# A change to a kernel

A Trainium2 kernel in raw Bass. Each change is traced through the code before it is run; then its result is given, and at the end why.

## The inputs

From the reference program:

~~~python
kernel_name = 'mk_adaln_attn_ffn_d1_seqx_r8_8a01f5'
~~~

The reference program's inputs, by name, type and shape:

~~~text
x: float32 [64, 32, 512]
itok_B_0_15: int32 [64]
itok_B_0_7: int32 [64]
L0_cond_weights: float32 [16, 32, 32]
L0_attn_Wq: float32 [512, 512]
L0_attn_Wk: float32 [128, 512]
L0_attn_Wv: float32 [128, 512]
L0_attn_Wo: float32 [512, 512]
L0_cond2_W: float32 [512, 512]
L0_cond2_Wr: float32 [8, 512]
L0_cond2_A: float32 [8, 16, 512]
L0_cond2_B: float32 [8, 512, 16]
L0_ffn_W: float32 [512, 512]
L0_ffn_bias: float32 [512]
L0_ffn_A: float32 [16, 16, 512]
L0_ffn_Bf: float32 [16, 512, 16]
L0_ffn_coeffs: float32 [16]
L0_ffn_scales: float32 [16]
~~~

## The kernel

This version passes the check below. Parts that the changes do not touch are left out, as marked.

~~~python
from contextlib import ExitStack
import concourse.bass as bass
from concourse import mybir
import numpy as np
P = 128
NSEQ, S, D = 64, 32, 512
SEQ_PER_TILE = P // S
TILES = NSEQ // SEQ_PER_TILE
PAIRS = TILES // 2
SLOTS = 2 * SEQ_PER_TILE
HKV, REP, HD = 8, 4, 16
C = D // P
QKV = D + 2 * HKV * HD
# ... lines 14 to 16 left out
FW = ROUT + D
HALF = FW // 2
OUT_A = HALF - ROUT
LANG_BIAS = 5.0
SCALING = 2.0
MASKED = -1.0e30
CHOOSE_STEPS, GATE_STEPS = 7, 11
F32 = mybir.dt.float32
F32R = mybir.dt.float32r
I32 = mybir.dt.int32
# ... lines 27 to 30 left out
K_COS, K_SIN, K_MASK, K_IOTA, K_GROUP, K_ID = np.cumsum([0, HD, HD, S, E2, HKV]).tolist()
# ... lines 32 to 35 left out
LOOP_FROM, LOOP_TO = 2, PAIRS - 2
def program(nc, x, xT, cond, lang, wcond, wqkv, wo, w2b2, a2r, wf, afbf, cs, bias, consts, out):
# ... lines 38 to 41 left out
    with ctx:
        def sb(name, shape, dt=F32):
            return ctx.enter_context(nc.sbuf_tensor(name, shape, dt))
# ... lines 45 to 54 left out
        iota = const[:, K_IOTA:K_IOTA + E2]
# ... lines 56 to 65 left out
        wfull_hi, wfull_lo = pair_of("wfull", [P, C, D])
# ... lines 67 to 72 left out
        fw_hi, fw_lo = pair_of("fw", [P, C, FW])
# ... lines 74 to 78 left out
        rope_sin = sb("rope_sin", [P, 5, P])
        qk = sb("qk", [P, 5, P])
        vst = sb("vst", [P, 2, P])
        QT_hi, QT_lo = pair_of("QT", [P, 2, SEQ_PER_TILE, REP, S])
        kT_hi = sb("kT_hi", [P, 2, P], F32R)
        kT_lo = sb("kT_lo", [P, 2, P])
        Kbd_hi, Kbd_lo = pair_of("Kbd", [P, 2, HKV, P])
        Vbd = sb("Vbd", [P, 2, SEQ_PER_TILE, 2, 64])
        v_dram = nc.dram_tensor("v_scratch", [2, P, P], F32).ap()
        att = sb("att", [P, 4, HKV, S])
        rowmax = sb("rowmax", [P, 2, HKV])
        rowsum = sb("rowsum", [P, 2, HKV])
        rowinv = sb("rowinv", [P, 2, HKV])
        PTs = wqkv_raw[:, 0, 0:4 * P].rearrange("p (a h n) -> p a h n", a=2, h=2)
        oT_hi, oT_lo = pair_of("oT", [P, REP, 2, SEQ_PER_TILE, S])
# ... lines 94 to 102 stand in the diff
        idx8 = sb("idx8", [P, E2], U32)
        idxf = sb("idxf", [P, 2])
        gs = sb("gs", [P, 8])
        first = sb("first", [P, E2])
        second = sb("second", [P, E2])
        gates = sb("gates", [P, E2])
        gh = sb("gh", [P, E2 * R2])
        ghT_hi, ghT_lo = pair_of("ghT", [P, P])
        b_mix = pb("b_mix", [P, 512])
        b_qkv = pb("b_qkv", [P, 1024])
        b_out0 = pb("b_out0", [P, 512])
        b_out1 = pb("b_out1", [P, 512])
        b_s = pb("b_s", [P, 512])
# ... lines 116 to 133 stand in the diff
        w_in = [sem(f"w_in{t}") for t in range(2)]
# ... lines 135 to 146 stand in the diff
        block = ctx.enter_context(nc.Block())
        @block.sync
        def _(sp):
            sp.dma_start(cond_sb[0:1, :], cond.rearrange("(a n) -> a n", a=1)).then_inc(sm["cond_in"], 16)
            sp.dma_start(const[:, :], consts).then_inc(sm["const_in"], 16)
            sp.wait_ge(sm["cond_in"], 16)
            sp.wait_ge(sm["zeroed"], 1)
            def settled():
                sp.wait_ge(sm["cond_in"], 16)
            def load_tokens(n, t):
                settled()
                sp.dma_start(xt[:, t, :], x_t[2 * n + t]).then_inc(x_in[t], 16)
# ... lines 159 to 164 left out
            def spread_v(k, t):
                if k == 0 and t == 0:
                    sp.wait_ge(sm["zeroed"], 2)
                src = v_dram[t].rearrange("(k b) (h g d) -> k (b h) g d", b=SEQ_PER_TILE, h=2, g=4)
                for g in range(4):
                    dst = Vbd[S * g:S * g + S, t, :, :, HD * g:HD * g + HD]
                    sp.dma_start(dst.rearrange("p b h d -> p (b h) d"), src[:, :, g, :]).then_inc(v_in[t], 16)
            def passed():
                sp.sem_inc(sm["sp_passed"], 1)
            def v_to_dram(n, k, t):
                sp.wait_ge(sm["v_out"], 2 * n + t + 1)
                if k > 0:
                    passed()
                    sp.wait_ge(v_in[t], 64 * n)
                sp.dma_start(v_dram[t].rearrange("(k b) c -> b k c", b=SEQ_PER_TILE),
                             vst[:, t, :]).then_inc(v_scr[t], 16)
            def body(i, k):
                if pair(k + 2):
                    if k > -2:
                        sp.wait_ge(sm["mixed"], 2 * (i + 1) + 1)
                    load_tokens(i + 2, 0)
# ... lines 186 to 192 stand in the diff
                    sp.dma_start(ids[:, :], lang[i - 1]).then_inc(sm["ids_in"], 16)
                if pair(k):
                    sp.wait_ge(v_scr[1], 16 * (i + 1))
                    if k > 0:
                        passed()
                        sp.wait_ge(sm["pv"], 8 * i)
                    spread_v(k, 1)
                if pair(k - 2):
                    sp.wait_ge(sm["y_sb"], 2 * (2 * (i - 2) + 2))
                    settled()
                    sp.dma_start(out_t[2 * (i - 2) + 1], y[:, 1, :]).then_inc(stored[1], 16)
                if pair(k + 1):
                    v_to_dram(i + 1, k + 1, 0)
                if pair(k + 2):
                    if k > -2:
                        sp.wait_ge(sm["mixed"], 2 * (i + 1) + 2)
                        load_tokens(i + 2, 1)
                    load_mixing(i + 2, 1)
                if pair(k):
                    if k == 0:
                        sp.wait_ge(sm["wfull_l"], C)
                    if k > 0:
                        sp.wait_ge(sm["x1_sum"], 2 * (i - 1) + 2)
                    settled()
                    sp.dma_start(xres[:, :, :], xT_p[:, :, bass.ds(i * (2 * P), 2 * P)]).then_inc(sm["xres_in"], 16)
                if pair(k + 1):
                    sp.wait_ge(v_scr[0], 16 * (i + 2))
                    if k >= 0:
                        passed()
                        sp.wait_ge(sm["pv"], 8 * i + 4)
                    spread_v(k + 1, 0)
                    v_to_dram(i + 1, k + 1, 1)
                if pair(k - 1):
                    sp.wait_ge(sm["y_sb"], 2 * (2 * (i - 1) + 1))
                    settled()
# ... lines 228 to 234 stand in the diff
        @block.gpsimd
        def _(pool):
# ... lines 237 to 244 left out
            def normalise(i, s):
                pool.wait_ge(sm["inverted"], 8 * i + s + 1)
                r = rowinv[:, s % 2, :].unsqueeze(2).broadcast_to([P, HKV, S])
                nc.gpsimd.tensor_tensor(att[:, s % 4], att[:, s % 4], r, ALU.mult).then_inc(sm["normed"], 1)
# ... lines 249 to 252 left out
            def k_blocks_low(n, t, h):
# ... lines 254 to 257 left out
                nc.gpsimd.tensor_tensor(Kbd_lo[:, t, heads, :], kT_lo[:, t, :].unsqueeze(1).broadcast_to(shape),
                                        group[:, heads].unsqueeze(2).broadcast_to(shape),
                                        ALU.mult).then_inc(sm["kbd_l"], 1)
            def x1_low(p, h):
                pool.wait_ge(sm["x1_h"], 2 * p + h + 1)
# ... lines 263 to 270 left out
            def body(i, k):
                for s in range(SLOTS):
# ... lines 273 to 286 left out
                    if (k, s) == (-1, 7):
                        for c in range(C // 2, C):
                            pool.wait_ge(sm["w2b2_h"], c + 1)
                            subtract(w2b2_lo[:, c, :], w2b2_raw[:, c, :], w2b2_hi[:, c, :], sm["w2b2_l"])
                        for c in range(C):
# ... lines 292 to 295 left out
                    if s == 3 and pair(k - 1) and k < PAIRS - 1:
                        x1_low(i - 1, 0)
                    if s == 3 and pair(k - 1) and k < PAIRS - 1:
                        x1_low(i - 1, 1)
                    if k == 0 and s == A2R_SLOT:
                        pool.wait_ge(sm["a2r_h"], 1)
                        subtract(fw_lo[:, :, 0:ROUT], a2r_sb[:, :, :], fw_hi[:, :, 0:ROUT], sm["a2r_l"])
# ... lines 303 to 308 stand in the diff
                act.dma_start(wqkv_raw[:, c, :], wqkv[:, c, :]).then_inc(wqkv_in[c], 16)
            for c in range(C):
                act.wait_ge(wqkv_in[c], 16)
                nc.scalar.copy(wqkv_hi[:, c, :], wqkv_raw[:, c, :]).then_inc(sm["wqkv_h"], 1)
            for dst, src in ((afbf_sb[:, :, :], afbf), (cw[:, 0:2, :], cs)):
                act.dma_start(dst, src).then_inc(sm["update_in"], 16)
            def load_later_weights():
                act.dma_start(wfull[:, :, :], wf).then_inc(sm["wf_in"], 16)
                act.wait_ge(sm["wqkv_l"], C)
# ... lines 318 to 322 left out
            def mix_high(n, t):
                act.wait_ge(sm["mixed"], 2 * n + t + 1)
                nc.scalar.copy(hT_hi[:, t].rearrange("p c n -> p (c n)"), b_mix[:, :]).then_inc(sm["hT_h"], 1)
            def value_copy(n, k, t):
# ... lines 327 to 329 left out
                nc.scalar.copy(vst[:, t, :], b_qkv[:, D + P:D + 2 * P]).then_inc(sm["v_out"], 1)
            def q_high(n, t):
                act.wait_ge(sm["qT"], 2 * n + t + 1)
                src = b_qkv[:, 0:D].rearrange("p (r b s) -> p b r s", r=REP, b=SEQ_PER_TILE)
                nc.scalar.copy(QT_hi[:, t], src).then_inc(sm["qT_h"], 1)
            def k_high(n, t):
                act.wait_ge(sm["kT"], 2 * n + t + 1)
                for g in range(HKV):
                    nc.scalar.activation(Kbd_hi[:, t, g, :], b_qkv[:, D:D + P], ACT.Identity, scale=group[:, g:g + 1])
                nc.scalar.copy(kT_hi[:, t, :], b_qkv[:, D:D + P]).then_inc(sm["kT_h"], 1)
            def probs_T_copy(i, k, s):
                act.wait_ge(sm["pT"], 8 * i + s + 1)
                if k > 0 or s >= 2:
                    act.wait_ge(sm["pv"], 8 * i + s - 1)
                nc.scalar.copy(PTs[:, s % 2].rearrange("p h n -> p (h n)"), b_pt[:, 0:2 * P]).then_inc(sm["pT_sb"], 1)
# ... lines 345 to 347 left out
                                     scale=float(HD) ** -0.5).then_inc(sm["expd"], 1)
            def o_high(i, t):
# ... lines 350 to 358 stand in the diff
            def gh_high(p, k, t):
                act.wait_ge(sm["ghT"], 2 * p + t + 1)
                nc.scalar.copy(ghT_hi[:, :], gated_columns(k, t)).then_inc(sm["ghT_h"], 1)
            def full_high(m):
                act.wait_ge(sm["wfull_sb"], m + 1)
                nc.scalar.copy(wfull_hi[:, m, :], wfull[:, m, :]).then_inc(sm["wfull_h"], 1)
            def fused_high(m):
                act.wait_ge(sm["fused_sb"], 2 * m + 2 if m < C else 2 * C + 1)
                dst = fw_hi[:, m, ROUT:FW] if m < C else bc_hi[:, :]
                nc.scalar.copy(dst, fused[:, m % 2, :]).then_inc(sm["fused_h"], 1)
            def body(i, k):
                for s in range(SLOTS):
                    if s == 6 and pair(k + 1):
# ... lines 372 to 378 stand in the diff
                            probs_T_copy(i - 1, k - 1, SLOTS - 2 + s)
                    elif pair(k):
                        probs_T_copy(i, k, s - 2)
# ... lines 382 to 385 left out
                    if s == 1 and pair(k - 2):
                        gh_high(i - 2, k - 2, 1)
                    if s == 2 and k == -1:
                        mix_high(0, 1)
# ... lines 390 to 396 stand in the diff
                        exps(i, 0)
                    if s == 1 and pair(k - 1):
# ... lines 399 to 413 stand in the diff
                    if (k, s) == (-1, 6):
                        for c in range(C // 2, C):
# ... lines 416 to 422 stand in the diff
                    if s == 7 and k == -1:
                        k_high(i + 1, 1)
# ... lines 425 to 428 left out
                    if k == -1 and s == 4:
                        act.wait_ge(sm["w2_in"], 16)
                        for c in range(C):
                            nc.scalar.copy(w2b2_hi[:, c, :], w2b2_raw[:, c, :]).then_inc(sm["w2b2_h"], 1)
                        act.wait_ge(sm["wo_in"], 16)
                        for c in range(C // 2):
                            nc.scalar.copy(wo_hi[:, c, :], wo_raw[:, c, :]).then_inc(sm["wo_h"], 1)
# ... lines 436 to 438 left out
                    if k == 0 and s == A2R_SLOT:
                        act.wait_ge(sm["a2r_in"], 16)
                        nc.scalar.copy(fw_hi[:, :, 0:ROUT], a2r_sb[:, :, :]).then_inc(sm["a2r_h"], 1)
# ... lines 442 to 447 stand in the diff
                nc.vector.tensor_tensor(dst, full, high.bitcast(F32), ALU.subtract).then_inc(signal, 1)
            def mix_low(n, t):
                dve.wait_ge(sm["hT_h"], 2 * n + t + 1)
                low(hT_lo[:, t].rearrange("p c n -> p (c n)"), b_mix[:, :],
                    hT_hi[:, t].rearrange("p c n -> p (c n)"), sm["hT_l"])
            def rope_products(n, k, t):
# ... lines 454 to 460 left out
                q = b_qkv[:, 0:D + P].rearrange("p (h d) -> p h d", d=HD)
# ... lines 462 to 464 left out
                nc.vector.tensor_tensor(c_out, q, cos.unsqueeze(1).broadcast_to([P, heads, HD]),
                                        ALU.mult).then_inc(sm["rope_terms"], 1)
                for lo, hi in ((0, half), (half, 0)):
                    nc.vector.tensor_tensor(s_out[:, :, lo:lo + half], q[:, :, hi:hi + half],
                                            sin[:, lo:lo + half].unsqueeze(1).broadcast_to([P, heads, half]),
                                            ALU.mult).then_inc(sm["rope_terms"], 1)
# ... lines 471 to 488 left out
            def row_sums(i, s):
                dve.wait_ge(sm["expd"], 8 * i + s + 1)
                nc.vector.tensor_reduce(rowsum[:, s % 2, :], att[:, s % 4], AX.X, ALU.add).then_inc(sm["summed"], 1)
                dve.wait_ge(sm["summed"], 8 * i + s + 1)
                nc.vector.reciprocal(rowinv[:, s % 2, :], rowsum[:, s % 2, :]).then_inc(sm["inverted"], 1)
            def o_low(i, t):
                dve.wait_ge(sm["oT_h"], 2 * i + t + 1)
                src = b_o[:, :].rearrange("p (b r s) -> p r b s", b=SEQ_PER_TILE, r=REP)
                low(oT_lo[:, :, t], src, oT_hi[:, :, t], sm["oT_l"])
            def add_residual(p, k, h):
# ... lines 499 to 510 stand in the diff
                    done[0] = done[0] + 1
                    instruction.then_inc(sm["gate_steps"], 1)
                def step(instruction):
                    count(instruction)
                    dve.wait_ge(sm["gate_steps"], done[0])
                return count, step
# ... lines 517 to 524 stand in the diff
                step(nc.vector.max(top8[:, :], logits[:, :]))
                count(nc.vector.tensor_tensor(gs[:, 0:1], top8[:, 1:2], top8[:, 0:1], ALU.subtract))
                step(nc.vector.max_index(idx8[:, :], top8[:, :], logits[:, :]))
                step(nc.vector.tensor_copy(idxf[:, :], idx8[:, 0:2]))
                count(nc.vector.tensor_scalar(first[:, :], iota, idxf[:, 0:1], None, ALU.is_equal))
            def weigh_experts(p, k, t):
                low_bank = output_banks(k, t)[0]
                count, step = gate_counters(GATE_STEPS * (2 * p + t) + CHOOSE_STEPS)
                dve.wait_ge(sm["gate_exp"], 2 * p + t + 1)
                count(nc.vector.tensor_scalar(gs[:, 2:3], gs[:, 1:2], 1.0 / SCALING, 1.0 / SCALING, ALU.mult, ALU.add))
                step(nc.vector.tensor_scalar(second[:, :], iota, idxf[:, 1:2], gs[:, 1:2], ALU.is_equal, ALU.mult))
                count(nc.vector.reciprocal(gs[:, 3:4], gs[:, 2:3]))
                step(nc.vector.tensor_tensor(gates[:, :], first[:, :], second[:, :], ALU.add))
                nc.vector.scalar_tensor_tensor(out=gh[:, :].rearrange("p (e r) -> p e r", e=E2),
                                               in0=low_bank[:, 0:E2 * R2].rearrange("p (e r) -> p e r", e=E2),
                                               scalar=gs[:, 3:4], in1=gates[:, :].unsqueeze(2).broadcast_to([P, E2, R2]),
                                               op0=ALU.mult, op1=ALU.mult).then_inc(sm["gated"], 1)
            def gh_low(p, k, t):
                dve.wait_ge(sm["ghT_h"], 2 * p + t + 1)
                low(ghT_lo[:, :], gated_columns(k, t), ghT_hi[:, :], sm["ghT_l"])
            def finish(p, k, t):
                if k == 0 and t == 0:
                    dve.wait_ge(sm["bias_in"], 16)
                dve.wait_ge(sm["fin2"], 2 * p + t + 1)
                dve.wait_ge(stored[t], 16 * (p + 1))
                banks = output_banks(k, t)
                nc.vector.tensor_tensor(y[:, t, 0:OUT_A], banks[0][:, ROUT:HALF], bias_sb[:, 0:OUT_A],
                                        ALU.add).then_inc(sm["y_sb"], 1)
                nc.vector.tensor_tensor(y[:, t, OUT_A:D], banks[1][:, 0:HALF], bias_sb[:, OUT_A:D],
                                        ALU.add).then_inc(sm["y_sb"], 1)
            def full_weight(m):
                dve.wait_ge(sm["wprod"], m + 1)
                nc.vector.tensor_tensor(wfull[:, m, :], b_out[m % 2][:, :], wfull[:, m, :],
                                        ALU.add).then_inc(sm["wfull_sb"], 1)
            def full_low(m):
                dve.wait_ge(sm["wfull_h"], m + 1)
                low(wfull_lo[:, m, :], wfull[:, m, :], wfull_hi[:, m, :], sm["wfull_l"])
            def fused_weight(m):
                dve.wait_ge(sm["wprod"], C + m + 1)
                if m >= 2:
                    dve.wait_ge(sm["fused_l"], m - 1)
                nc.vector.tensor_copy(fused[:, m % 2, :], b_out[m % 2][:, :]).then_inc(sm["fused_sb"], 1)
                if m < C:
                    dve.wait_ge(sm["fused_sb"], 2 * m + 1)
                    block_m = fused[:, m % 2, P * m:P * m + P]
# ... lines 570 to 576 stand in the diff
                    if s == 0 and pair(k - 1):
                        row_sums(i - 1, SLOTS - 1)
                    if s == 0 and k > 0 and pair(k + 1):
                        mix_low(i + 1, 1)
                    if s == 1 and pair(k - 2):
                        gh_low(i - 2, k - 2, 1)
                    if s == 6 and pair(k):
                        row_sums(i, s - 1)
# ... lines 585 to 590 left out
                    if s not in (0, 6) and pair(k):
                        row_sums(i, s - 1)
                    if s == 1 and pair(k - 1):
                        o_low(i - 1, 1)
                    if s == 2 and pair(k + 1):
                        rope_products(i + 1, k + 1, 0)
                    if s == 3 and k == -1:
                        mix_low(0, 1)
                        dve.wait_ge(sm["wf_in"], 16)
# ... lines 600 to 634 stand in the diff
                        nc.vector.tensor_tensor(cw[:, 2, :], cw[:, 0, :], cw[:, 1, :], ALU.mult).then_inc(sm["scaled"], 1)
                        dve.wait_ge(sm["scaled"], 1)
                        for e in range(2):
                            nc.vector.tensor_scalar(bf_sb[:, e, :], bf_sb[:, e, :], cw[:, 2, e:e + 1], None,
                                                    ALU.mult).then_inc(sm["scaled"], 1)
# ... lines 640 to 644 left out
                    if (k, s) == (-1, 5):
                        full_low(0)
                        full_low(1)
                        for c in range(C // 2):
                            dve.wait_ge(sm["w2b2_h"], c + 1)
                            low(w2b2_lo[:, c, :], w2b2_raw[:, c, :], w2b2_hi[:, c, :], sm["w2b2_l"])
# ... lines 651 to 653 left out
                    if k == 0 and s in FUSED_SLOTS:
                        fused_weight(FUSED_SLOTS.index(s))
            for c in range(C):
# ... lines 657 to 662 stand in the diff
                for c, (sh, sl, mh, ml) in enumerate(chunks):
                    for n, (a, b) in enumerate(((sh, mh), (sh, ml), (sl, mh))):
                        last = nc.tensor.matmul(dst, a, b, start=(first and c == 0 and n == 0),
                                                stop=(final and c == len(chunks) - 1 and n == 2))
                return last
            def mix(n, t):
                pe.wait_ge(x_in[t], 16 * (n + 1))
                pe.wait_ge(w_in[t], 64 * (n + 1))
                for c in range(C):
                    last = nc.tensor.matmul(b_mix[:, P * c:P * c + P], xt[:, t, P * c:P * c + P], wbd[:, t, :],
                                            start=True, stop=True)
                last.then_inc(sm["mixed"], 1)
            def project_q(n, k, t):
# ... lines 676 to 678 left out
                for part in range(2):
                    if k == 0 and t == 0:
                        pe.wait_ge(sm["wqkv_l"], 2 * part + 2)
                    last = split_product(b_qkv[:, 0:D],
                                         [(hT_hi[:, t, c], hT_lo[:, t, c], wqkv_hi[:, c, 0:D], wqkv_lo[:, c, 0:D])
                                          for c in (2 * part, 2 * part + 1)], part == 0, part == 1)
                last.then_inc(sm["q_done"], 1)
            def project_kv(n, k, t):
                if k > 0 or t > 0:
                    pe.wait_ge(sm["kT_l"], 2 * n + t)
                split_product(b_qkv[:, D:QKV], [(hT_hi[:, t, c], hT_lo[:, t, c], wqkv_hi[:, c, D:QKV],
                                                 wqkv_lo[:, c, D:QKV]) for c in range(C)]).then_inc(sm["kv_done"], 1)
            def transpose_qk(n, t):
                pe.wait_ge(sm["roped"], 2 * n + t + 1)
                for r in range(REP):
                    last = nc.tensor.transpose(b_qkv[:, P * r:P * r + P], qk[:, r, :], ident)
                last.then_inc(sm["qT"], 1)
                pe.wait_ge(sm["v_out"], 2 * n + t + 1)
                nc.tensor.transpose(b_qkv[:, D:D + P], qk[:, REP, :], ident).then_inc(sm["kT"], 1)
# ... lines 698 to 709 left out
            def probs_T(i, k, s):
                pe.wait_ge(sm["normed"], 8 * i + s + 1)
                if k > 0 or s > 0:
                    pe.wait_ge(sm["pT_sb"], 8 * i + s)
                for h in range(2):
                    last = nc.tensor.transpose(b_pt[:, P * h:P * h + P],
                                               att[:, s % 4, 4 * h:4 * h + 4].rearrange("p g k -> p (g k)"), ident)
                last.then_inc(sm["pT"], 1)
            def values(i, k, s):
                t, b = s // SEQ_PER_TILE, s % SEQ_PER_TILE
                pe.wait_ge(sm["pT_sb"], 8 * i + s + 1)
                if b == 0:
                    pe.wait_ge(v_in[t], 64 * (i + 1))
                    if k > 0 or t > 0:
                        pe.wait_ge(sm["oT_l"], 2 * i + t)
                for h in range(2):
                    last = nc.tensor.matmul(b_o[64 * h:64 * h + 64, P * b:P * b + P], Vbd[:, t, b, h, :],
                                            PTs[:, s % 2, h, :], start=True, stop=True)
                last.then_inc(sm["pv"], 1)
            def output_projection(p, k, c):
                if c % 2 == 0 and 0 < k < PAIRS - 1:
                    pe.wait_ge(sm["y_sb"], 4 * p - 1 + c // 2)
                if c == 0:
                    if k == 0:
                        pe.wait_ge(sm["fused_sb"], 2 * C + 1)
                        pe.wait_ge(sm["wo_l"], C)
                    pe.wait_ge(sm["oT_l"], 2 * p + 2)
# ... lines 737 to 761 stand in the diff
                else:
                    last.then_inc(sm["fin_rest"], 1)
            def transpose_gated(p, k, t):
                pe.wait_ge(sm["gated"], 2 * p + t + 1)
                nc.tensor.transpose(gated_columns(k, t), gh[:, :], ident).then_inc(sm["ghT"], 1)
            def add_experts(p, k, t):
                banks = output_banks(k, t)
                pe.wait_ge(sm["ghT_l"], 2 * p + t + 1)
                for n, (a, b) in enumerate(((ghT_hi, bc_hi), (ghT_hi, bc_lo), (ghT_lo, bc_hi))):
                    nc.tensor.matmul(banks[0][:, ROUT:HALF], a[:, :], b[:, 0:OUT_A], start=False, stop=(n == 2),
                                     skip_group_check=True)
                    last = nc.tensor.matmul(banks[1][:, 0:HALF], a[:, :], b[:, OUT_A:D], start=False, stop=(n == 2),
                                            skip_group_check=True)
                last.then_inc(sm["fin2"], 1)
            def update_product(m):
# ... lines 777 to 781 left out
                for e in range(2):
                    last = nc.tensor.matmul(b_out[m % 2][:, :], af_sb[:, e, P * m:P * m + P], bf_sb[:, e, :],
                                            start=(e == 0), stop=(e == 1))
                last.then_inc(sm["wprod"], 1)
            def fused_product(m):
                if m == 0:
                    pe.wait_ge(sm["wfull_l"], C)
                    pe.wait_ge(sm["w2b2_l"], C)
                if m >= 2:
                    pe.wait_ge(sm["fused_sb"], 2 * (m - 2) + 1)
                cols = slice(P * m, P * m + P)
                last = split_product(b_out[m % 2][:, :], [(w2b2_hi[:, c, cols], w2b2_lo[:, c, cols], wfull_hi[:, c, :],
                                                           wfull_lo[:, c, :]) for c in range(C)])
# ... lines 795 to 808 stand in the diff
                    if late:
                        probs_T(*before)
                    if s == 0:
# ... lines 812 to 814 left out
                        if late:
                            values(*before)
                        if a_next:
                            project_q(i + 1, k + 1, 0)
                    if s == 1:
                        if w_tail:
# ... lines 821 to 836 left out
                    if s == 2:
                        if w_now:
                            output_projection(i - 1, k - 1, 0)
                            output_projection(i - 1, k - 1, 1)
                        if k == 0:
                            fused_product(1)
                    if s == 3:
                        if w_now:
                            output_projection(i - 1, k - 1, 2)
                        if k == -1:
                            update_product(1)
                        if k == 0:
# ... lines 849 to 883 stand in the diff
                        if w_now and k < PAIRS - 2:
                            output_layers(i - 1, k - 1, 1, 1)
# ... lines 886 to 888 left out
                            fused_product(4)
                        if a_next:
# ... lines 891 to 900 stand in the diff
           L0_ffn_coeffs, L0_ffn_scales):
    import concourse.bacc as _bacc
    from concourse.bass_utils import run_bass_kernel_spmd as _run
    def chunked(w, n=C):
# ... lines 905 to 913 left out
    lang = np.asarray(itok_B_0_7).reshape(PAIRS, 2, SEQ_PER_TILE, 1)
    lang = np.broadcast_to(lang, (PAIRS, 2, SEQ_PER_TILE, S)).reshape(PAIRS, 2, P).transpose(0, 2, 1)
# ... lines 916 to 951 left out
~~~

## The check

Each version is built for the chip and then run in the instruction-level simulator with its race detector on. The run must end, and the outputs must be finite and agree with the reference within bounds. A version can fail by a data race, a semaphore race, a deadlock, NaN or inf, wrong values, a read of memory that it has not written, or a refusal by the build. The simulator fills memory that was never written with NaN and refuses most reads of bytes that still belong to an earlier tile. The race detector takes semaphore waits and drains, with what follows from them, as order. Queue order serves between TensorE's matmuls and transposes, except in the row-tile case below; on another engine it does not order a compute instruction's write after an earlier compute instruction's read, whatever the distance. It also counts as data races, when nothing orders them, two engines on one PSUM bank and 32-partition quadrant, reads included; two matmuls from different row tiles of one tiling mode into one bank and quadrant; and two Pool instructions in which different Q7 cores both read or both write the same 16 partitions, the cores being counted from each operand's start partition. A wait on an engine's compute instruction covers its earlier compute instructions. Most reads of SBUF or PSUM bytes last written under another tensor's name are refused, padding included.

## Change 1, to the kernel above

~~~diff
--- before.py
+++ after.py
@@ -94,9 +94,11 @@
         xres = wfull[:, 0:2, :].rearrange("p a (b n) -> p (a b) n", b=2)
         y = afbf_sb[:, 0:2, :]
         x1 = afbf_sb[:, 2:4, :].rearrange("p a (b n) -> p (a b) n", b=2)
-        x1_hi = wfull_hi[:, 0:2, :].rearrange("p a (b n) -> p (a b) n", b=2)
-        x1_lo = wfull_hi[:, 2:4, :].rearrange("p a (b n) -> p (a b) n", b=2)
+        x1_hi, x1_lo = [wfull_hi[:, 2 * a:2 * a + 2, :].rearrange("p a (b n) -> p (a b) n", b=2) for a in range(2)]
+        x1_hi_last, x1_lo_last = [wfull_lo[:, 2 * a:2 * a + 2, :].rearrange("p a (b n) -> p (a b) n", b=2)
+                                  for a in range(2)]
         ids = sb("ids", [P, 2], I32)
+        ids_last = sb("ids_last", [P, 2], I32)
         lbias = sb("lbias", [P, E2])
         logits = sb("logits", [P, E2])
         top8 = sb("top8", [P, E2])
@@ -116,18 +118,20 @@
         b_pt = pb("b_pt", [P, 512])
         b_o = pb("b_o", [P, 512])
         b_out = [b_out0, b_out1]
+        def product_banks(k):
+            return [b_qkv[:, 0:512], b_qkv[:, 512:1024]] if k == PAIRS - 1 else b_out
+        def x1_parts(k):
+            return (x1_hi, x1_lo) if k < PAIRS - 1 else (x1_hi_last, x1_lo_last)
         def output_banks(k, t):
-            if k == PAIRS - 1 and t == 1:
-                return [b_qkv[:, 0:512], b_qkv[:, 512:1024]]
-            return b_out
+            return product_banks(k) if t == 0 else b_out
         def gated_columns(k, t):
-            return b_qkv[:, QKV:QKV + P] if t == 0 and k < PAIRS - 1 else b_mix[:, 0:P]
+            return b_qkv[:, QKV:QKV + P] if t == 0 and k < PAIRS - 2 else b_mix[:, 0:P]
         names = """const_in cond_in update_in wf_in w2_in wo_in a2r_in bias_in zeroed wqkv_h wqkv_l wo_h wo_l
             scaled wprod wfull_sb wfull_h wfull_l w2b2_h w2b2_l fused_sb fused_h fused_l a2r_h a2r_l
             mixed hT_h hT_l q_done kv_done rope_terms roped v_out qT kT qT_h qT_l kT_h kT_l kbd_l
             scored masked maxed shifted expd summed inverted normed pT pT_sb pv oT_h oT_l
             wo_done x1_sum x1_h x1_l fin fin_rest gate_steps gate_exp gated ghT ghT_h ghT_l fin2 y_sb
-            xres_in ids_in sp_passed"""
+            xres_in ids_in ids_last_in sp_passed"""
         sm = {n: sem(n) for n in names.split()}
         wqkv_in = [sem(f"wqkv_in{c}") for c in range(C)]
         x_in = [sem(f"x_in{t}") for t in range(2)]
@@ -135,12 +139,12 @@
         v_scr = [sem(f"v_scr{t}") for t in range(2)]
         v_in = [sem(f"v_in{t}") for t in range(2)]
         stored = [sem(f"stored{t}") for t in range(2)]
-        def steps(engine, body):
+        def steps(engine, body, last=PAIRS - 1):
             for i in range(-2, LOOP_FROM):
                 body(i, i)
             with engine.Fori(LOOP_FROM, LOOP_TO) as i:
                 body(i, LOOP_FROM)
-            for i in range(LOOP_TO, PAIRS + 2):
+            for i in range(LOOP_TO, last + 1):
                 body(i, i)
         def pair(k):
             return 0 <= k < PAIRS
@@ -186,7 +190,9 @@
                     if k == -2:
                         load_tokens(0, 1)
                     load_mixing(i + 2, 0)
-                if pair(k - 1):
+                if k == 1:
+                    sp.dma_start(ids_last[:, :], lang[PAIRS - 1]).then_inc(sm["ids_last_in"], 16)
+                if pair(k - 1) and k < PAIRS:
                     if k > 1:
                         sp.wait_ge(sm["gated"], 2 * (i - 2) + 2)
                     settled()
@@ -228,7 +234,7 @@
                     sp.dma_start(out_t[2 * (i - 1)], y[:, 0, :]).then_inc(stored[0], 16)
             for t in range(2):
                 sp.sem_inc(stored[t], 16)
-            steps(sp, body)
+            steps(sp, body, PAIRS + 1)
             for t in range(2):
                 sp.wait_ge(stored[t], 16 * (PAIRS + 1))
                 sp.wait_ge(v_scr[t], 16 * PAIRS)
@@ -303,6 +309,7 @@
                     if (k, s) in FUSED_SPLITS:
                         fused_low(FUSED_SPLITS.index((k, s)))
             steps(pool, body)
+            normalise(PAIRS - 1, SLOTS - 1)
         @block.scalar
         def _(act):
             for c in range(C):
@@ -350,9 +357,9 @@
                 act.wait_ge(sm["pv"], 8 * i + 4 * t + 4)
                 src = b_o[:, :].rearrange("p (b r s) -> p r b s", b=SEQ_PER_TILE, r=REP)
                 nc.scalar.copy(oT_hi[:, :, t], src).then_inc(sm["oT_h"], 1)
-            def x1_high(p, h):
+            def x1_high(p, k, h):
                 act.wait_ge(sm["x1_sum"], 2 * p + h + 1)
-                nc.scalar.copy(x1_hi[:, 2 * h:2 * h + 2, :], x1[:, 2 * h:2 * h + 2, :]).then_inc(sm["x1_h"], 1)
+                nc.scalar.copy(x1_parts(k)[0][:, 2 * h:2 * h + 2, :], x1[:, 2 * h:2 * h + 2, :]).then_inc(sm["x1_h"], 1)
             def gate_exp(p, t):
                 act.wait_ge(sm["gate_steps"], GATE_STEPS * (2 * p + t) + 4)
                 nc.scalar.activation(gs[:, 1:2], gs[:, 0:1], ACT.Exp).then_inc(sm["gate_exp"], 1)
@@ -372,7 +379,7 @@
                         value_copy(i + 1, k + 1, 1)
                     if s == 6 and pair(k):
                         o_high(i, 0)
-                    if s == 6 and pair(k - 1):
+                    if s == 6 and pair(k - 1) and k < PAIRS - 1:
                         gh_high(i - 1, k - 1, 0)
                     if s < 2:
                         if pair(k - 1):
@@ -390,7 +397,7 @@
                     if s == 3 and pair(k + 1):
                         q_high(i + 1, 0)
                     if s == 3 and pair(k - 1):
-                        x1_high(i - 1, 0)
+                        x1_high(i - 1, k - 1, 0)
                     if (k, s) == (0, 0):
                         mix_high(1, 1)
                     if s == 1 and pair(k):
@@ -399,15 +406,13 @@
                         o_high(i - 1, 1)
                     if pair(k) and s > 0:
                         exps(i, s)
-                    if s == 6 and k == PAIRS:
-                        gate_exp(i - 1, 1)
                     if s == 1 and pair(k + 1):
                         value_copy(i + 1, k + 1, 0)
-                    if s == 3 and pair(k - 1):
-                        x1_high(i - 1, 1)
+                    if s == (3 if k < PAIRS - 1 else 5) and pair(k - 1):
+                        x1_high(i - 1, k - 1, 1)
                     if s == 4 and k >= 0 and pair(k + 1):
                         k_high(i + 1, 0)
-                    if s == 5 and pair(k - 1):
+                    if s == (5 if k < PAIRS - 1 else 7) and pair(k - 1):
                         gate_exp(i - 1, 0)
                     if s == 6 and pair(k + 2):
                         mix_high(i + 2, 0)
@@ -416,7 +421,7 @@
                             nc.scalar.copy(wo_hi[:, c, :], wo_raw[:, c, :]).then_inc(sm["wo_h"], 1)
                     if s == 7 and k == -2:
                         load_later_weights()
-                    if s == 7 and pair(k - 1) and k < PAIRS:
+                    if s == 7 and pair(k - 1) and k < PAIRS - 1:
                         gate_exp(i - 1, 1)
                     if s == 7 and pair(k + 1):
                         q_high(i + 1, 1)
@@ -442,6 +447,18 @@
                     if (k, s) in FUSED_SPLITS:
                         fused_high(FUSED_SPLITS.index((k, s)))
             steps(act, body)
+            p, q = PAIRS - 2, PAIRS - 1
+            probs_T_copy(q, q, 6)
+            gh_high(p, p, 0)
+            probs_T_copy(q, q, 7)
+            o_high(q, 1)
+            gate_exp(p, 1)
+            x1_high(q, q, 0)
+            gh_high(p, p, 1)
+            x1_high(q, q, 1)
+            for t in range(2):
+                gate_exp(q, t)
+                gh_high(q, q, t)
         @block.vector
         def _(dve):
             def low(dst, full, high, signal):
@@ -499,12 +516,13 @@
                 dve.wait_ge(sm["wo_done"], 2 * p + h + 1)
                 dve.wait_ge(sm["xres_in"], 16 * (p + 1))
                 nc.vector.tensor_tensor(x1[:, 2 * h:2 * h + 2, :],
-                                        output_banks(k, 1)[h].rearrange("p (c n) -> p c n", c=2),
+                                        product_banks(k)[h].rearrange("p (c n) -> p c n", c=2),
                                         xres[:, 2 * h:2 * h + 2, :], ALU.add).then_inc(sm["x1_sum"], 1)
             def late_x1_low(p, h):
                 chunks = slice(2 * h, 2 * h + 2)
+                hi, lo = x1_parts(p)
                 dve.wait_ge(sm["x1_h"], 2 * p + h + 1)
-                low(x1_lo[:, chunks, :], x1[:, chunks, :], x1_hi[:, chunks, :], sm["x1_l"])
+                low(lo[:, chunks, :], x1[:, chunks, :], hi[:, chunks, :], sm["x1_l"])
             def gate_counters(start):
                 done = [start]
                 def count(instruction):
@@ -517,8 +535,12 @@
             def choose_experts(p, k, t):
                 low_bank = output_banks(k, t)[0]
                 count, step = gate_counters(GATE_STEPS * (2 * p + t))
-                dve.wait_ge(sm["ids_in"], 16 * (p + 1))
-                step(nc.vector.tensor_scalar(lbias[:, :], iota, ids[:, t:t + 1], LANG_BIAS, ALU.is_equal, ALU.mult))
+                if k < PAIRS - 1:
+                    dve.wait_ge(sm["ids_in"], 16 * (p + 1))
+                else:
+                    dve.wait_ge(sm["ids_last_in"], 16)
+                language = (ids if k < PAIRS - 1 else ids_last)[:, t:t + 1]
+                step(nc.vector.tensor_scalar(lbias[:, :], iota, language, LANG_BIAS, ALU.is_equal, ALU.mult))
                 dve.wait_ge(sm["fin"], 2 * p + t + 1)
                 step(nc.vector.tensor_tensor(logits[:, :], low_bank[:, E2 * R2:ROUT], lbias[:, :], ALU.add))
                 nc.vector.tensor_copy(gs[:, 6:7], logits[:, 0:1])
@@ -570,7 +592,7 @@
                     nc.vector.tensor_tensor(block_m, block_m, ident, ALU.add).then_inc(sm["fused_sb"], 1)
             def body(i, k):
                 for s in range(SLOTS):
-                    if s == 7 and pair(k - 1):
+                    if s == 7 and pair(k - 1) and k < PAIRS - 1:
                         finish(i - 1, k - 1, 0)
                     if s == 7 and pair(k + 1):
                         rope_products(i + 1, k + 1, 1)
@@ -600,35 +622,32 @@
                         full_weight(0)
                     if s == 3 and pair(k - 1):
                         add_residual(i - 1, k - 1, 0)
-                        if k >= PAIRS - 1:
+                        if k == PAIRS - 1:
                             late_x1_low(i - 1, 0)
                     if s == 3 and pair(k + 1):
                         q_low(i + 1, 0)
-                    if s == 3 and pair(k - 1):
+                    if s == (3 if k < PAIRS - 1 else 5) and pair(k - 1):
                         add_residual(i - 1, k - 1, 1)
-                        if k >= PAIRS - 1:
+                        if k == PAIRS - 1:
                             late_x1_low(i - 1, 1)
-                    if s == 6 and pair(k - 1):
+                    if s == 6 and pair(k - 1) and k < PAIRS - 1:
                         gh_low(i - 1, k - 1, 0)
-                    if s == 6 and k == PAIRS:
-                        choose_experts(i - 1, k - 1, 1)
-                        weigh_experts(i - 1, k - 1, 1)
                     if s == 6 and pair(k):
                         o_low(i, 0)
                     if s == 1 and pair(k - 2):
                         finish(i - 2, k - 2, 1)
                     if s == (5 if k >= 0 else 4) and pair(k + 1):
                         k_low(i + 1, 0)
-                    if s == 5 and pair(k - 1):
+                    if s == (5 if k < PAIRS - 1 else 7) and pair(k - 1):
                         choose_experts(i - 1, k - 1, 0)
                         weigh_experts(i - 1, k - 1, 0)
                     if s == 7 and pair(k + 2):
                         mix_low(i + 2, 0)
-                    if s == 7 and pair(k - 1) and k < PAIRS:
+                    if s == 7 and pair(k - 1) and k < PAIRS - 1:
                         choose_experts(i - 1, k - 1, 1)
                     if s == 7 and pair(k + 1):
                         q_low(i + 1, 1)
-                    if s == 7 and pair(k - 1) and k < PAIRS:
+                    if s == 7 and pair(k - 1) and k < PAIRS - 1:
                         weigh_experts(i - 1, k - 1, 1)
                     if k == -1 and s == 0:
                         dve.wait_ge(sm["update_in"], 16 * 2)
@@ -657,6 +676,27 @@
                 dve.wait_ge(sm["wqkv_h"], c + 1)
                 low(wqkv_lo[:, c, :], wqkv_raw[:, c, :], wqkv_hi[:, c, :], sm["wqkv_l"])
             steps(dve, body)
+            p, q = PAIRS - 2, PAIRS - 1
+            row_sums(q, 7)
+            gh_low(p, p, 0)
+            finish(p, p, 0)
+            o_low(q, 1)
+            choose_experts(p, p, 1)
+            weigh_experts(p, p, 1)
+            add_residual(q, q, 0)
+            late_x1_low(q, 0)
+            add_residual(q, q, 1)
+            gh_low(p, p, 1)
+            late_x1_low(q, 1)
+            finish(p, p, 1)
+            choose_experts(q, q, 0)
+            weigh_experts(q, q, 0)
+            gh_low(q, q, 0)
+            choose_experts(q, q, 1)
+            weigh_experts(q, q, 1)
+            finish(q, q, 0)
+            gh_low(q, q, 1)
+            finish(q, q, 1)
         @block.tensor
         def _(pe):
             def split_product(dst, chunks, first=True, final=True):
@@ -737,25 +777,24 @@
                 o = [(wo_hi[:, r, P * c:P * c + P], wo_lo[:, r, P * c:P * c + P],
                       oT_hi[:, r].rearrange("p t b s -> p (t b s)"), oT_lo[:, r].rearrange("p t b s -> p (t b s)"))
                      for r in range(REP)]
-                last = split_product(output_banks(k, 1)[c // 2][:, 256 * (c % 2):256 * (c % 2) + 256], o)
+                last = split_product(product_banks(k)[c // 2][:, 256 * (c % 2):256 * (c % 2) + 256], o)
                 if c % 2:
                     last.then_inc(sm["wo_done"], 1)
             def output_layers(p, k, t, h):
                 if t == 0 and h == 0:
                     pe.wait_ge(sm["x1_sum"], 2 * p + 2)
-                    if k == PAIRS - 1:
-                        pe.wait_ge(sm["y_sb"], 4 * p)
                     if k == 0:
                         pe.wait_ge(sm["fused_l"], C + 1)
                         pe.wait_ge(sm["a2r_l"], 1)
-                if t == 1 and k < PAIRS - 1:
-                    pe.wait_ge(sm["y_sb"], 2 * (2 * p) + h + 1)
+                if t == 1:
+                    pe.wait_ge(sm["y_sb"], 4 * p + h + 1 if k < PAIRS - 1 else 4 * p - 1 + h)
+                hi, lo = x1_parts(k)
                 tok, cols = slice(P * t, P * t + P), slice(HALF * h, HALF * h + HALF)
                 for part in range(2):
                     if t == 0 and h == 0:
                         pe.wait_ge(sm["x1_l"], 2 * p + part + 1)
                     last = split_product(output_banks(k, t)[h][:, 0:HALF],
-                                         [(x1_hi[:, c, tok], x1_lo[:, c, tok], fw_hi[:, c, cols], fw_lo[:, c, cols])
+                                         [(hi[:, c, tok], lo[:, c, tok], fw_hi[:, c, cols], fw_lo[:, c, cols])
                                           for c in (2 * part, 2 * part + 1)], part == 0, part == 1)
                 if h == 0:
                     last.then_inc(sm["fin"], 1)
@@ -795,14 +834,15 @@
                 last.then_inc(sm["wprod"], 1)
             def body(i, k):
                 a_next, a_after, w_now, w_tail = pair(k + 1), pair(k + 2), pair(k - 1), pair(k - 2)
+                closing = k == PAIRS - 1
                 for s in range(SLOTS):
                     if pair(k) and s != 1:
                         scores(i, k, s)
-                    if s == 0 and k >= PAIRS - 1 and w_tail and k <= PAIRS:
+                    if s == 0 and closing:
                         output_layers(i - 2, k - 2, 1, 1)
                     late = pair(k - 1) if s < 2 else pair(k)
                     before = (i - 1, k - 1, SLOTS - 2 + s) if s < 2 else (i, k, s - 2)
-                    if s == 6 and w_now:
+                    if s == 6 and w_now and not closing:
                         if a_next:
                             pe.wait_ge(sm["v_out"], 2 * (i + 1) + 2)
                         transpose_gated(i - 1, k - 1, 0)
@@ -849,35 +889,36 @@
                             fused_product(2)
                         if a_next:
                             transpose_qk(i + 1, 0)
-                        if w_now:
+                        if w_now and not closing:
                             output_projection(i - 1, k - 1, 3)
                         if k == -1:
                             update_product(2)
                     if s == 4:
                         if a_next:
                             project_q(i + 1, k + 1, 1)
+                        if closing:
+                            output_projection(i - 1, k - 1, 3)
                     if s == 5:
-                        if w_now and k != PAIRS - 1:
+                        if w_now and not closing:
                             output_layers(i - 1, k - 1, 0, 0)
-                        if w_now:
                             output_layers(i - 1, k - 1, 0, 1)
                         if k == 0:
                             fused_product(3)
                         if a_next:
                             project_kv(i + 1, k + 1, 1)
-                        if k == PAIRS:
-                            output_layers(i - 1, k - 1, 1, 0)
                     if s == 6:
-                        if k == PAIRS:
-                            output_layers(i - 1, k - 1, 1, 1)
                         if a_after:
                             mix(i + 2, 0)
-                        if w_now:
+                        if closing:
+                            output_layers(i - 1, k - 1, 0, 0)
+                        elif w_now:
                             add_experts(i - 1, k - 1, 0)
                     if s == 7:
                         if pair(k):
                             values(i, k, SLOTS - 4)
-                        if w_now and k < PAIRS:
+                        if closing:
+                            output_layers(i - 1, k - 1, 0, 1)
+                        elif w_now:
                             output_layers(i - 1, k - 1, 1, 0)
                         if pair(k):
                             values(*before)
@@ -891,10 +932,29 @@
                             transpose_qk(i + 1, 1)
                     if late and s not in (0, 1, 6, 7):
                         values(*before)
-                    if s == 4 and k == PAIRS - 1:
-                        output_layers(i - 1, k - 1, 0, 0)
             pe.wait_ge(sm["const_in"], 16)
             steps(pe, body)
+            p, q = PAIRS - 2, PAIRS - 1
+            probs_T(q, q, 6)
+            transpose_gated(p, p, 0)
+            values(q, q, 6)
+            add_experts(p, p, 0)
+            probs_T(q, q, 7)
+            values(q, q, 7)
+            output_layers(p, p, 1, 0)
+            for c in range(C):
+                output_projection(q, q, c)
+            transpose_gated(p, p, 1)
+            output_layers(p, p, 1, 1)
+            add_experts(p, p, 1)
+            output_layers(q, q, 0, 0)
+            output_layers(q, q, 0, 1)
+            output_layers(q, q, 1, 0)
+            transpose_gated(q, q, 0)
+            output_layers(q, q, 1, 1)
+            add_experts(q, q, 0)
+            transpose_gated(q, q, 1)
+            add_experts(q, q, 1)
 _OUT = (NSEQ, S, D)
 def kernel(x, itok_B_0_15, itok_B_0_7, L0_cond_weights, L0_attn_Wq, L0_attn_Wk, L0_attn_Wv, L0_attn_Wo,
            L0_cond2_W, L0_cond2_Wr, L0_cond2_A, L0_cond2_B, L0_ffn_W, L0_ffn_bias, L0_ffn_A, L0_ffn_Bf,
~~~

### Trace

1. Hunks in order.
- x1_hi/x1_lo keep their places in wfull_hi. x1_hi_last/x1_lo_last are chunks 0:2 and 2:4 of wfull_lo. ids_last is new, 8 bytes per partition.
- product_banks(7) is the two banks of b_qkv; output_banks(7,0) is b_qkv and (7,1) is b_out. gated_columns moves (6,0) to b_mix. There is one new semaphore.
- steps ends at k=7 for the compute engines and k=9 for SP.
- SP loads lang[7] into ids_last at k=1 and drops the ids load at k=8.
- Pool gains normalise(7,7) after the loop.
- ACT, DVE and PE have some k=7 work moved to later slots, and the k=8/9 bodies become straight code.
- output_layers has new y_sb counts.

2. Constants: TILES=16, PAIRS=8, SLOTS=8, loop trips 2..5, then k=6,7 unrolled; p=6, q=7. Every changed branch tests Python integers such as k. The dynamic trips use k=2, so they keep their old branches: `3 if k < PAIRS - 1` gives 3, and `closing` is false.

3. Does x1_hi_last overwrite live data? wfull_lo is last read by fused_product at k=0. ACT writes it in the epilogue after `act.wait_ge(sm["x1_sum"], 2 * p + h + 1)` = 15, which depends on PE's wo_done, far behind those products. It is the same tensor name, and reads follow x1_h/x1_l. The pair_of line is left out; wfull_lo already serves as a split_product operand next to hi operands, so it is a legal matmul operand beside fw_hi and fw_lo.

4. k=7 on PE.
- s=0: output_layers(5,1,1) waits y_sb 22, which is finish(5,0).
- s=2: projection c=0 waits 4*6-1=23 and s=3 c=2 waits 24. Both come from DVE finish(5,1) at s=1.
- s=4: projection c=3 gives wo_done 14.
- DVE s=3 adds half 0 (wo_done 13) and s=5 half 1 (14). ACT x1_high runs at s=3 and s=5; late_x1_low follows, so x1_l reaches 13 and 14.
- PE s=6 output_layers(6,0,0) waits x1_sum 14 and x1_l 13/14, all reachable; fin becomes 13.
- DVE s=7 choose(6,0) waits fin 13. ACT gate_exp(6,0) is at s=7 after its exps. No cycle.

5. Can the later projection (6,3) race with o_high(7,0), which overwrites oT_hi? o_high waits pv 8*7+4=60, from values(7,3) at PE s=5. Projection c=3 is issued at s=4, and matmuls complete in program order. The overwrite is ordered; o_low waits oT_h.

6. Counts entering the epilogue. PE body 7 did values for slots 0..5 (pv 62) and probs_T to slot 5. The epilogue probs_T(6) needs normed 63 and pT_sb 62. Pool's own slot code is partly left out; the one added normalise(7,7) matches DVE's row_sums(q,7), which was at s=0 of k=8. ACT's copy of slot 6 waits pT 63, pv 61; slot 7 waits pT 64, pv 62, supplied by values(q,6).

7. Joint run of the epilogues.
- DVE row_sums(7,7); PE transposes (6,0) on gated 13; ACT gh_high gives ghT_h 13, DVE gh_low gives ghT_l 13; PE add_experts gives fin2 13; DVE finish(6,0) gives y_sb 26.
- PE probs_T(7), values(7): pv 64. ACT o_high gives oT_h 16, DVE o_low gives oT_l 16.
- PE output_layers(6,1,0) waits y_sb 25, then fin 14. DVE choose(6,1), ACT gate_exp, DVE weigh: gated 14.
- PE projects pair 7 (oT_l 16); wo_done 15, 16. DVE adds half 0, ACT x1_high(q,0), late low, add half 1.
- PE transposes (6,1); ACT gh_high(6,1); DVE gh_low, ghT_l 14. PE output_layers(6,1,1) on y_sb 26, then add_experts: fin2 14. ACT x1_high(q,1), DVE low, finish(6,1): y_sb 28.
- PE layers (7,0,0), (7,0,1), then (7,1,0) waiting 4*7-1=27. DVE choose/weigh (7,0), PE transpose, ACT gh_high, DVE gh_low. PE (7,1,1) waits 28, add_experts(7,0): fin2 15. DVE choose/weigh (7,1) needs fin 16, already issued. finish(7,0), gated 16, the last transpose, gh_low, finish(7,1): y_sb 32.
All terminate.

8. SP. At k=7: ids load waits gated 12, xres load waits x1_sum 14, then the store waits y_sb 26. At k=8: 28, 30. At k=9: 32. This is the DVE order. xres_in reaches 128 before add_residual(q) passes. finish(7,t) waits stored 128 = the initial 16 plus seven stores.

9. Is b_qkv free when PE projects pair 7 there? The y_sb wait is skipped for k=7, but `pe.wait_ge(sm["oT_l"], 2 * p + 2)` = 16 covers DVE's earlier reads, and o_low waited oT_h, covering ACT's. The earlier b_qkv uses end there.

10. PSUM bank conflicts. add_residual(q,0) reads b_qkv bank 0 while c=2,3 write bank 1: separate banks. output_layers(7,0,0) waits x1_sum 16 before rewriting. weigh(6,1) reads b_out0 while PE is in b_qkv, b_mix or b_out1. add_experts(6,1) waits ghT_l 14, behind gated. For (7,1), bank b_out0 was read by finish's first add (27), b_out1 by the second (28); the waits match exactly. finish(7,0) on b_qkv overlaps only b_mix and b_out work.

11. b_mix now carries (6,0), (6,1), (7,0), (7,1). Before each transpose PE has passed the previous add_experts' ghT_l: 12, 13, 14, 15. That covers the DVE read, and the ACT read through ghT_h. mix_low(7,1) is at k=6, earlier on DVE. ghT_hi is rewritten only after a transpose that follows the preceding add_experts in PE order. gh is rewritten by DVE after ghT_h for the previous transpose.

12. x1 is rewritten by add_residual(q) after DVE waited x1_h 13/14 and did its own low reads. Is that DVE write after a DVE read ordered? gh_low(p,0) waits ghT_h 13, reached through transpose_gated after PE's x1_l 14 wait. So ordered.

13. Accumulation: add_experts uses start=False on columns just written by output_layers, whose first matmul starts the bank. For (7,0) nothing else starts in b_qkv between them; for (7,1) nothing else starts in b_out. Values hold.

14. ids_last: choose(7,t) waits ids_last_in 16, the only increment. ids_in totals 16*7, which choose(6,t) waits for.

15. Weighing: no fault found. The riskiest access is pair 7's projection into b_qkv, closed by the oT_l 16 wait; next is the (7,1) reuse of b_out, closed by y_sb 27/28. Residual doubt lies in the unseen Pool slot code. The forecast is a pass.

Verdict before the run: it passes the check (chance of passing: 86 in 100).

### Result

The version passed the check.

## Why change 1 passed

A near version failed with a data race:

~~~text
RaceCondition: Single-core race (core 0)
WRITE(wfull_hi) without proper synchronization with prior op READ(wfull_hi) which is PE instruction #1846, but this WRITE is only synchronized with PE instructions through #1819.
Prior Instruction I-4332 :  PE Matmult out=[dt.float32@b_out1_set:[[512, 128], [1, 324]]] in=[dt.float32r@fw_lo_set+324:[[2592, 128], [1, 324]], dt.float32r@wfull_hi_set+128:[[2048, 128], [1, 128]]] start_tensor_calc=False stop_tensor_calc=False tile_size=(128, 128) tile_position=(0, 0) 
[cut]
~~~

From that version to this one (the hunks that bear on the fault; 2 others are left out):

~~~diff
--- before.py
+++ after.py
@@ -95,6 +95,7 @@
         y = afbf_sb[:, 0:2, :]
         x1 = afbf_sb[:, 2:4, :].rearrange("p a (b n) -> p (a b) n", b=2)
-        x1_hi = wfull_hi[:, 0:2, :].rearrange("p a (b n) -> p (a b) n", b=2)
-        x1_lo = wfull_hi[:, 2:4, :].rearrange("p a (b n) -> p (a b) n", b=2)
+        x1_hi, x1_lo = [wfull_hi[:, 2 * a:2 * a + 2, :].rearrange("p a (b n) -> p (a b) n", b=2) for a in range(2)]
+        x1_hi_last, x1_lo_last = [wfull_lo[:, 2 * a:2 * a + 2, :].rearrange("p a (b n) -> p (a b) n", b=2)
+                                  for a in range(2)]
         ids = sb("ids", [P, 2], I32)
         ids_last = sb("ids_last", [P, 2], I32)
@@ -120,4 +121,6 @@
         def product_banks(k):
             return [b_qkv[:, 0:512], b_qkv[:, 512:1024]] if k == PAIRS - 1 else b_out
+        def x1_parts(k):
+            return (x1_hi, x1_lo) if k < PAIRS - 1 else (x1_hi_last, x1_lo_last)
         def output_banks(k, t):
             return product_banks(k) if t == 0 else b_out
@@ -355,7 +358,7 @@
                 src = b_o[:, :].rearrange("p (b r s) -> p r b s", b=SEQ_PER_TILE, r=REP)
                 nc.scalar.copy(oT_hi[:, :, t], src).then_inc(sm["oT_h"], 1)
-            def x1_high(p, h):
+            def x1_high(p, k, h):
                 act.wait_ge(sm["x1_sum"], 2 * p + h + 1)
-                nc.scalar.copy(x1_hi[:, 2 * h:2 * h + 2, :], x1[:, 2 * h:2 * h + 2, :]).then_inc(sm["x1_h"], 1)
+                nc.scalar.copy(x1_parts(k)[0][:, 2 * h:2 * h + 2, :], x1[:, 2 * h:2 * h + 2, :]).then_inc(sm["x1_h"], 1)
             def gate_exp(p, t):
                 act.wait_ge(sm["gate_steps"], GATE_STEPS * (2 * p + t) + 4)
@@ -451,7 +454,7 @@
             o_high(q, 1)
             gate_exp(p, 1)
-            x1_high(q, 0)
+            x1_high(q, q, 0)
             gh_high(p, p, 1)
-            x1_high(q, 1)
+            x1_high(q, q, 1)
             for t in range(2):
                 gate_exp(q, t)
@@ -518,6 +521,7 @@
             def late_x1_low(p, h):
                 chunks = slice(2 * h, 2 * h + 2)
+                hi, lo = x1_parts(p)
                 dve.wait_ge(sm["x1_h"], 2 * p + h + 1)
-                low(x1_lo[:, chunks, :], x1[:, chunks, :], x1_hi[:, chunks, :], sm["x1_l"])
+                low(lo[:, chunks, :], x1[:, chunks, :], hi[:, chunks, :], sm["x1_l"])
             def gate_counters(start):
                 done = [start]
@@ -785,4 +789,5 @@
                 if t == 1:
                     pe.wait_ge(sm["y_sb"], 4 * p + h + 1 if k < PAIRS - 1 else 4 * p - 1 + h)
+                hi, lo = x1_parts(k)
                 tok, cols = slice(P * t, P * t + P), slice(HALF * h, HALF * h + HALF)
                 for part in range(2):
@@ -790,5 +795,5 @@
                         pe.wait_ge(sm["x1_l"], 2 * p + part + 1)
                     last = split_product(output_banks(k, t)[h][:, 0:HALF],
-                                         [(x1_hi[:, c, tok], x1_lo[:, c, tok], fw_hi[:, c, cols], fw_lo[:, c, cols])
+                                         [(hi[:, c, tok], lo[:, c, tok], fw_hi[:, c, cols], fw_lo[:, c, cols])
                                           for c in (2 * part, 2 * part + 1)], part == 0, part == 1)
                 if h == 0:
~~~

The easiest place to break is the tail, where pair 7's activations are split while pair 6's second tile is still being multiplied. PE issues the projections of `q` first and `output_layers(p, p, 1, 1)` only afterwards. `x1_high(q, q, 0)` waits for `x1_sum` 15. That value needs `wo_done` 15 from those projections, so it says nothing about the later product.

In the near version that copy wrote `x1_hi` in `wfull_hi`. The message's prior read goes to `b_out1` from `fw_lo_set+324` and `wfull_hi_set+128`. That is h = 1, tile 1, chunk 0 of `x1_hi`. In the epilogue it fits `output_layers(p, p, 1, 1)`. The message says the write was synchronized with PE only through #1819, while the read is #1846. The message is cut before it names the write, but the numbers identify it. From the last matmul of projection c = 1, which raises `wo_done` to 15, projections c = 2 and 3 add 24 matmuls and `transpose_gated(p, p, 1)` adds one transpose. The second matmul of `output_layers(p, p, 1, 1)` is then 27 instructions on, and 1819 + 27 = 1846. So the write is ordered only by `x1_sum` 15, which is the wait of `x1_high(q, 0)`, and that copy covers chunk 0 of `x1_hi`.

Here `return (x1_hi, x1_lo) if k < PAIRS - 1 else (x1_hi_last, x1_lo_last)` sends pair 7's halves to `wfull_lo`. Its printed readers, the fused products, are long finished. ACT, DVE and PE all choose through `x1_parts`, so writer and reader agree. The deciding rule comes from the check and the message: a write needs semaphore order after another engine's earlier read.

On a chip. No chip run of this version is shown, and a pass in the simulator leaves that open.

The trace in hindsight. The forecast was right, but the trace reached it only partly by the real reason. Step 3 showed that `wfull_lo` is dead. It never asked whether `output_layers(6,1,1)` still reads `wfull_hi` when pair 7 is split, which is the hazard the buffer removes. Step 15 named the `b_qkv` projection as riskiest instead.

Step 6 is false in "slot 7 waits pT 64, pv 62, supplied by values(q,6)". `values` for slot 5 brings `pv` to 62, and `values(q, q, 6)` brings it to 63. The conclusion is unaffected.

Step 3 left the definition of `pair_of` unseen, and steps 6 and 15 left part of Pool's slot code open. The pass settles both doubts for the simulator.

To carry over. When a software pipeline's tail is reordered so that the next pair's producer can run before the last product of the current pair, check that the producer's wait covers that product's reads, or that the two pairs use separate buffers.
